# A change to a kernel

A Trainium2 kernel in raw Bass. Each change is traced through the code before it is run; then its result is given, and at the end why.

## The inputs

From the reference program:

~~~python
kernel_name = 'mk_prb_d1_jaxref_r4_01d94d'
~~~

The reference program's inputs, by name, type and shape:

~~~text
L0_attn_x: float32 [2, 2048, 256]
L0_attn_Wq: float32 [256, 256]
L0_attn_bq: float32 [256]
L0_attn_Wk: float32 [256, 256]
L0_attn_bk: float32 [256]
L0_attn_Wv: float32 [256, 256]
L0_attn_bv: float32 [256]
L0_attn_Wu: float32 [256, 256]
L0_attn_bu: float32 [256]
L0_attn_Wo: float32 [256, 256]
L0_attn_bo: float32 [256]
L0_attn_scale: float32 [256]
L0_ffn_Wg: float32 [8, 256]
L0_ffn_ln_scale: float32 [8, 256]
L0_ffn_ln_bias: float32 [8, 256]
L0_ffn_W1: float32 [8, 256, 64]
L0_ffn_b1: float32 [8, 64]
L0_ffn_W2: float32 [8, 64, 256]
L0_ffn_b2: float32 [8, 256]
~~~

## The kernel

This version passes the check below. Parts that the changes do not touch are left out, as marked.

~~~python
import concourse.bass as bass
from concourse import mybir
from contextlib import ExitStack
F32 = mybir.dt.float32
F32R = mybir.dt.float32r
BF16 = mybir.dt.bfloat16
ALU = mybir.AluOpType
ACT = mybir.ActivationFunctionType
AX = mybir.AxisListType
# ... lines 10 to 15 stand in the diff
STEPS = B * T // NT
KT = D // P
HPG = P // DH
MT = NE * HE // P
LN_EPS = 1e-5
RMS_EPS = 1e-8
OFF = -1e30
ENGINES = ("pe", "act", "dve", "pool")
class Counts:
    def __init__(self, me, eng, sems, body=None):
# ... lines 26 to 28 left out
        self.marks = {}
        self.i = None
        self.waited = {}
        self.scaled = {}
    def value(self, sem, count):
        if self.i is None:
            return count
        return self.scaled[sem] + (self.start[sem] + count)
    def wait(self, *names, apart=False):
        issued = False
        for name in names:
            if name not in self.marks:
                continue
            sem, count = self.marks[name]
            if self.me and count > self.waited.get(sem, -10 ** 9):
                self.waited[sem] = count
                if self.i is not None or count > 0:
                    self.eng.wait_ge(self.sems[sem], self.value(sem, count))
                    issued = True
                    if self.me == "sp" and self.i is not None:
                        self.eng.sem_inc(self.apart["sp"], 1)
        if apart and issued and self.me != "sp" and self.i is not None:
            self.eng.sem_inc(self.apart[self.me], 1)
    def op(self, who, issue, after=(), mark=None, apart=False):
        ins = None
        if who == self.me:
            self.wait(*after, apart=apart)
            ins = issue(self.eng)
        if mark:
            if ins is not None:
                ins.then_inc(self.sems[who], 1)
            self.count[who] += 1
            self.marks[mark] = (who, self.count[who])
    def dma(self, who, sem, issue, after=(), n=1):
        if who == self.me:
            self.wait(*after, apart=True)
            for ins in issue(self.eng):
                ins.then_inc(self.sems[sem], 16)
        self.count[sem] += 16 * n
        self.marks[sem] = (sem, self.count[sem])
    def loop(self, times, body):
# ... lines 70 to 78 left out
        self.start, before = dict(self.count), dict(self.count)
        self.count = {n: 0 for n in self.sems}
        if self.body:
            self.marks = {name: (sem, count - per[sem]) for name, (sem, count) in self.body["marks"].items()}
# ... lines 83 to 92 left out
        last = {n: before[n] + (times - 1) * per[n] for n in self.sems}
        self.marks = {name: (sem, count + last[sem]) for name, (sem, count) in self.marks.items()}
        self.count = {n: before[n] + times * per[n] for n in self.sems}
def build(nc, ins, out):
    ctx = ExitStack()
    with ctx:
        def sb(name, shape, dt=F32):
            return ctx.enter_context(nc.sbuf_tensor(name, shape, dt))
        def bank(name):
            return ctx.enter_context(nc.psum_tensor(name, [P, 512], F32))
        ident = sb("ident", [P, P])
        causal = sb("causal", [P, HPG, P])
        diag = sb("diag", [P, KT, P])
        ones = sb("ones", [P, P])
        half_pow = sb("half_pow", [P, CH])
        inv_half_pow = sb("inv_half_pow", [P, CH])
        rank = sb("rank", [P, CH, NE])
        expert_off = sb("expert_off", [P, NE, HE], BF16)
        w_hi = sb("w_hi", [P, KT, 4, D], F32R)
        w_lo = sb("w_lo", [P, KT, 4, D], F32R)
        wo_hi = sb("wo_hi", [P, KT, D], F32R)
        wo_lo = sb("wo_lo", [P, KT, D], F32R)
        w1_hi = sb("w1_hi", [P, KT, NE * HE], F32R)
# ... lines 116 to 130 stand in the diff
        xn_hi = sb("xn_hi", [P, KT, NT], F32R)
        xn_lo = sb("xn_lo", [P, KT, NT], F32R)
        xh_hi = sb("xh_hi", [P, KT, NT], F32R)
        xh_lo = sb("xh_lo", [P, KT, NT], F32R)
        pre = [sb(f"pre{j}", [P, NT]) for j in (0, 1)]
        act_out = [sb(f"act_out{j}", [P, NT]) for j in (0, 1)]
# ... lines 137 to 141 left out
        k_tok = sb("k_tok", [P, CH, D])
        v_tok = sb("v_tok", [P, CH, D])
        energy = [sb(f"energy{c}", [P, KT, 512]) for c in (0, 1)]
        state = [sb(f"state{b}", [P, D]) for b in (0, 1)]
        kv_new = sb("kv_new", [P, D])
# ... lines 147 to 150 left out
        h_hi = sb("h_hi", [P, MT, NT], F32R)
        h_lo = sb("h_lo", [P, MT, NT], F32R)
        ya = sb("ya", [P, KT, NT])
        yf = sb("yf", [P, KT, NT])
        sq = ya
        x_res = sb("x_res", [P, CH, D])
        o = sb("o", [P, CH, D])
# ... lines 158 to 164 stand in the diff
        ssq = sb("ssq", [P, NT])
        stats = [sb(f"stats{j}", [P, CH, 6]) for j in (0, 1)]
        mv = [sb(f"mv{j}", [P, CH, 2]) for j in (0, 1)]
        eps_var = [sb(f"eps_var{j}", [P, CH]) for j in (0, 1)]
        neg_mean = [sb(f"neg_mean{j}", [P, CH]) for j in (0, 1)]
        rstd = [sb(f"rstd{j}", [P, CH]) for j in (0, 1)]
        shift = [sb(f"shift{j}", [P, CH]) for j in (0, 1)]
# ... lines 172 to 180 stand in the diff
        o_bank = [bank(f"att_bank{t}") for t in range(KT)]
        kv_bank = bank("kv_bank")
        dma_sems = ["w_k", "w_v", "w_q", "w_u", "w_o", "w_1", "w_2", "w_small", "x_even", "x_odd", "heads",
                    "res", "store"]
        sems = {n: ctx.enter_context(nc.semaphore(f"s_{n}")) for n in list(ENGINES) + dma_sems}
        apart = {n: ctx.enter_context(nc.semaphore(f"s_apart_{n}")) for n in ("dve", "pool", "sp")}
        x_steps = ins["x"].rearrange("b (i c p) d -> i b p c d", c=CH, p=P)
        out_steps = out.rearrange("b (i c p) d -> i b p c d", c=CH, p=P)
        def f32(ap):
            return ap.bitcast(F32)
        def schedule(c):
            op, dma = c.op, c.dma
            turn = [0]
            def next_bank():
# ... lines 195 to 203 stand in the diff
            def load_x(i, b):
                dma("sp", ("x_even", "x_odd")[b], lambda e: [e.dma_start(x_in[b][:, :, :], x_steps[i, b])],
                    after=(f"xh{b} transposed",))
            def norm(b, j, src, dst, src_ready, dst_free, who):
                def stat(e):
                    for k in range(CH):
                        last = e.bn_stats(stats[j][:, k, :], src[:, k, :])
                    return last
                op("dve", stat, after=src_ready, mark=f"stats{j}")
                def aggr(e):
                    for k in range(CH):
                        last = e.bn_aggr(mv[j][:, k, :], stats[j][:, k, :])
                    return last
                op("dve", aggr, after=(f"stats{j}", f"norm{j} scalars"), mark=f"mv{j}", apart=True)
                op("pool", lambda e: e.tensor_scalar(eps_var[j][:, :], mv[j][:, :, 1], LN_EPS, 1.0, ALU.add, ALU.mult),
                   after=(f"mv{j}",), mark=f"eps_var{j}", apart=True)
                op("pool", lambda e: e.tensor_scalar(neg_mean[j][:, :], mv[j][:, :, 0], -1.0, 1.0, ALU.mult, ALU.mult),
# ... lines 221 to 225 left out
                def apply(e):
                    for k in range(CH):
                        last = e.tensor_scalar(dst[:, k, :], src[:, k, :], rstd[j][:, k:k + 1], shift[j][:, k:k + 1],
# ... lines 229 to 233 left out
            def norm_again(b, who="pool"):
                norm(b, 1, xn, x_in[b], ("norm0 done",), (), who)
                c.marks[f"xh{b} ready"] = c.marks["norm1 done"]
            def transpose_tokens(src, t, name, ready, done=None):
                bk, free = next_bank()
                def go(e):
                    for k in range(CH):
                        last = e.transpose(bk[:, k * P:(k + 1) * P], src[:, k, t * P:(t + 1) * P], ident[:, :])
                    return last
                op("pe", go, after=(ready, free), mark=name)
                return bk, free
            def transpose_xn(t):
                bk, free = transpose_tokens(xn, t, f"xn T{t}", "norm0 done")
                c.marks["xn transposed"] = c.marks[f"xn T{t}"]
                split(xn_hi[:, t, :], xn_lo[:, t, :], bk[:, :], (f"xn T{t}", "projected"), free, f"xnT{t}")
            def transpose_xh(b, t):
                bk, free = transpose_tokens(x_in[b], t, f"xh T{t}", f"xh{b} ready")
                c.marks[f"xh{b} transposed"] = c.marks[f"xh T{t}"]
                split(xh_hi[:, t, :], xh_lo[:, t, :], bk[:, :], (f"xh T{t}", "hidden products"), free, f"xhT{t}")
            def products(bk, passes, first=True, last=True):
                def go(e):
                    for n, (w, x) in enumerate(passes):
                        ins_ = e.matmul(bk, w, x, start=(n == 0), stop=(n == len(passes) - 1))
                    return ins_
                return go
            def three(w_h, w_l, x_h, x_l, tiles):
                out_ = []
                for k in range(tiles):
                    out_ += [(w_h(k), x_h(k)), (w_h(k), x_l(k)), (w_l(k), x_h(k))]
                return out_
            def project(b, what, t):
                wi = "kvqu".index(what)
                j = t
                bk, free = next_bank()
                name = f"{what}{t}"
                rows = slice(t * P, (t + 1) * P)
                op("pe", products(bk[:, :], three(lambda k: w_hi[:, k, wi, rows], lambda k: w_lo[:, k, wi, rows],
                                                  lambda k: xn_hi[:, k, :], lambda k: xn_lo[:, k, :], KT)),
                   after=("xnT0 split", "xnT1 split", free), mark=f"{name} product")
                c.marks["projected"] = c.marks[f"{name} product"]
                op("act", lambda e: e.activation(pre[j][:, :], bk[:, :], ACT.Identity,
                                                 bias=vecs[:, 2 * wi + t:2 * wi + t + 1]),
                   after=(f"{name} product", f"pre{j} used"), mark=f"{name} pre")
                c.marks[free] = c.marks[f"{name} pre"]
                dst = {"k": kT[b], "v": vT, "q": qT[b], "u": uT[b]}[what]
                if what in "kq":
                    op("act", lambda e: e.activation(act_out[j][:, :], pre[j][:, :], ACT.Exp),
                       after=(f"{name} pre",), mark=f"{name} exp")
                    op("dve", lambda e: e.tensor_scalar(pre[j][:, :], pre[j][:, :], -1.0, -1.0, ALU.add, ALU.max),
                       after=(f"{name} exp",), mark=f"{name} linear")
                    op("dve", lambda e: e.scalar_tensor_tensor(dst[:, t, :], act_out[j][:, :], 1.0, pre[j][:, :],
                                                               ALU.min, ALU.add),
                       after=(f"{name} linear",) + ((f"heads",) if what == "q" else ()), mark=f"{name} ready{b}")
                else:
                    op("act", lambda e: e.activation(act_out[j][:, :], pre[j][:, :], ACT.Tanh, scale=0.5),
                       after=(f"{name} pre",), mark=f"{name} tanh")
                    op("dve", lambda e: e.scalar_tensor_tensor(dst[:, t, :], act_out[j][:, :], 1.0, pre[j][:, :],
                                                               ALU.add, ALU.mult),
                       after=(f"{name} tanh",) + (("v in tokens",) if what == "v" else ()), mark=f"{name} ready{b}")
                c.marks[f"pre{j} used"] = c.marks[f"{name} ready{b}"]
            def spread_heads(b, after=()):
                def go(e):
                    return [e.dma_start(q_heads[DH * n:DH * (n + 1), :, n, :], qT[b][DH * n:DH * (n + 1), :, :])
                            for n in range(HPG)]
# ... lines 298 to 305 stand in the diff
                   after=("logits", "logits in tokens"), mark="logit_T")
# ... lines 307 to 341 stand in the diff
                bk, free = next_bank()
                def go(e):
                    for k in (0, 1):
                        for t in range(KT):
                            col = k * D + t * P
                            tok = (2 * half + k) * P
                            last = e.transpose(bk[:, col:col + P], src[:, t, tok:tok + P], ident[:, :])
                    return last
                name = f"{what} T{half}"
                op("pe", go, after=ready + (free,), mark=name)
                c.marks[f"{what} in tokens"] = c.marks[name]
                op("act", lambda e: e.activation(dst[:, 2 * half:2 * half + 2, :].rearrange("p c d -> p (c d)"),
                                                 bk[:, :], ACT.Copy), after=(name,) + dst_free,
                   mark=f"{what}_tok{half}")
                c.marks[free] = c.marks[f"{what}_tok{half}"]
# ... lines 357 to 366 left out
            def attend(b, k):
                for t in range(KT):
                    def go(e, t=t):
                        tok = slice(k * P, (k + 1) * P)
                        e.matmul(o_bank[t][:, tok], state[b][:, t * P:(t + 1) * P], qT[b][:, t, tok],
                                 start=True, stop=False, skip_group_check=True)
                        for n in range(HPG):
                            last = e.matmul(o_bank[t][DH * n:DH * (n + 1), tok],
                                            v_tok[:, k, t * P + DH * n:t * P + DH * (n + 1)],
                                            energy[k % 2][:, t, P * n:P * (n + 1)],
                                            start=False, stop=True, skip_group_check=True,
                                            tile_position=(0, DH * n))
                        return last
                    op("pe", go, after=(f"energy{t} masked", f"state{b}", "v_tok0", "v_tok1", f"att{t} read"),
                       mark=f"att{t}")
                c.marks[f"attended{k % 2}"] = c.marks["att1"]
                def kv(e):
                    for t in range(KT):
                        cols = slice(t * P, (t + 1) * P)
                        last = e.matmul(kv_bank[:, cols], k_tok[:, k, cols], v_tok[:, k, cols],
                                        start=True, stop=True)
                    return last
                op("pe", kv, after=("k_tok0", "k_tok1", "kv masked"), mark="kv")
                op("dve", lambda e: e.tensor_tensor(kv_new[:, :], kv_bank[:, 0:D],
                                                    diag[:, :, :].rearrange("p t n -> p (t n)"), ALU.mult),
                   after=("kv", f"state{b}"), mark="kv masked")
                op("dve", lambda e: e.tensor_tensor(state[b][:, :], state[b][:, :], kv_new[:, :], ALU.add),
                   after=("kv masked", "att1"), mark=f"state{b}")
            def attention_out(b):
                for t in range(KT):
                    op("act", lambda e, t=t: e.activation(sq[:, t, :], o_bank[t][:, :], ACT.Square),
                       after=(f"att{t}", "ya in tokens"), mark=f"sq{t}")
# ... lines 399 to 404 stand in the diff
                                                              ALU.subtract),
# ... lines 406 to 413 stand in the diff
            def inverse_rms():
                bk, free = next_bank()
                def go(e):
                    for k in range(CH):
                        last = e.transpose(bk[:, k * P:(k + 1) * P], ssq[:, k * P:(k + 1) * P], ident[:, :])
                    return last
                op("pe", go, after=("ssq", free), mark="ssq in tokens")
                op("dve", lambda e: e.tensor_scalar(ms[:, :], bk[:, :].rearrange("p (c n) -> p c n", c=CH)[:, :, 0], 1.0 / D, None, ALU.mult),
                   after=("ssq in tokens",), mark="ms")
                c.marks[free] = c.marks["ms"]
                op("pool", lambda e: e.tensor_tensor(rms[:, :], ms[:, :], half_pow[:, :], ALU.pow),
                   after=("ms",), mark="rms")
                op("pool", lambda e: e.tensor_scalar(rms[:, :], rms[:, :], RMS_EPS, 1.0, ALU.add, ALU.mult),
                   after=("rms",), mark="rms eps", apart=True)
                op("dve", lambda e: e.reciprocal(rinv[:, :], rms[:, :]), after=("rms eps",), mark="rinv")
            def attention_product(t):
                bk, free = next_bank()
                cols = slice(t * P, (t + 1) * P)
# ... lines 432 to 436 left out
                c.marks[free] = c.marks[f"ya{t}"]
            def hidden(b, m):
                bk, free = next_bank()
                cols = slice(m * P, (m + 1) * P)
                j = m % 2
                op("pe", products(bk[:, :], three(lambda k: w1_hi[:, k, cols], lambda k: w1_lo[:, k, cols],
# ... lines 443 to 445 left out
                   after=("xhT0 split", "xhT1 split", "off_T", free), mark="hidden products")
                op("act", lambda e: e.activation(h[j][:, :], bk[:, :], ACT.Gelu, bias=h_bias[:, m:m + 1]),
                   after=("hidden products", f"h{j} split"), mark=f"h{j}")
                c.marks[free] = c.marks[f"h{j}"]
                op("dve", lambda e: e.tensor_copy(h_hi[:, m, :], h[j][:, :]),
                   after=(f"h{j}", "expert products"), mark=f"h{j} hi")
                op("pool", lambda e: e.tensor_tensor(h_lo[:, m, :], h[j][:, :], f32(h_hi[:, m, :]), ALU.subtract),
                   after=(f"h{j} hi",), mark=f"h{j} split")
# ... lines 454 to 460 stand in the diff
                c.marks[f"expert products{b}"] = c.marks["expert products"]
                op("act", lambda e: e.activation(yf[:, t, :], bk[:, :], ACT.Identity, bias=vecs[:, 8 + t:9 + t]),
                   after=("expert products", "yf in tokens"), mark=f"yf{t}")
                c.marks[free] = c.marks[f"yf{t}"]
            def load_residual(i, b):
                dma("sp", "res", lambda e: [e.dma_start(x_res[:, :, :], x_steps[i, b])], after=("attention added",))
            def finish(i, b):
                for half in (0, 1):
                    bk, free = next_bank()
                    def tr(src):
                        def go(e):
                            for k in (0, 1):
                                for t in range(KT):
                                    tok = (2 * half + k) * P
                                    last = e.transpose(bk_[:, k * D + t * P:k * D + (t + 1) * P],
                                                       src[:, t, tok:tok + P], ident[:, :])
                            return last
# ... lines 478 to 480 left out
                    def add(e):
                        for k in (0, 1):
                            n = 2 * half + k
                            last = e.scalar_tensor_tensor(o[:, n, :], bk[:, k * D:(k + 1) * D], rinv[:, n:n + 1],
# ... lines 485 to 499 left out
            def tr_at(src, bk, half):
                def go(e):
                    for k in (0, 1):
                        for t in range(KT):
                            tok = (2 * half + k) * P
                            last = e.transpose(bk[:, k * D + t * P:k * D + (t + 1) * P],
                                               src[:, t, tok:tok + P], ident[:, :])
                    return last
                return go
            def constants():
# ... lines 510 to 519 left out
                op("pool", lambda e: e.affine_select(out=expert_off[:, :, :], in_=expert_off[:, :, :],
                                                     compare_op=ALU.is_equal, fill=0.0, base=0,
                                                     pattern=[[-1, NE], [0, HE]], channel_multiplier=1),
# ... lines 523 to 525 left out
                def zeros(e):
                    e.memset(diag[:, :, :], 0.0)
                    e.memset(ones[:, :], 1.0)
                    for n in range(NE):
                        e.memset(rank[:, :, n:n + 1], float(NE - n))
                    for b in (0, 1):
# ... lines 532 to 541 stand in the diff
                def blocks(e):
                    for n in range(HPG):
                        last = e.memset(diag[DH * n:DH * (n + 1), :, DH * n:DH * (n + 1)], 0.5)
# ... lines 545 to 628 stand in the diff
                        for k in range(KT):
# ... lines 630 to 636 stand in the diff
                    op("dve", lambda e, x=x, rows=rows: e.tensor_tensor(
# ... lines 638 to 643 stand in the diff
                ni = i + b
                units = [(w, t) for w in "kvqu" for t in range(KT)]
                load_residual(i, b)
                if norm_next:
                    load_x(i + 1, b)
                for k in range(CH):
                    scores(b, k)
                    if project_next:
                        for w, t in units[2 * k:2 * k + 2]:
                            project(n, w, t)
# ... lines 654 to 656 left out
                    if k == 2 and norm_next:
                        norm_again(b)
                if project_next:
                    gate_logits()
# ... lines 661 to 684 left out
                if project_next:
                    gate_rows(n)
                finish(i, b)
            c.op("act", lambda e: e.preload_act_table(ACT.Exp))
            constants()
# ... lines 690 to 727 stand in the diff
                tick(c.i if c.i is not None else 0, 1)
            c.loop(pairs - 1, body)
            tick(pairs - 1, 0, norm_next=False)
            tick(pairs - 1, 1, project_next=False, norm_next=False)
            if c.me == "sp":
# ... lines 733 to 737 left out
        for me in list(ENGINES) + ["sp"]:
# ... lines 739 to 758 left out
        @block.sync
        def _(eng):
            run("sp", eng)
def kernel(**inputs):
    import numpy as np
# ... lines 764 to 775 stand in the diff
    return result.results[0]["out"]
~~~

## The check

Each version is built for the chip and then run in the instruction-level simulator with its race detector on. The run must end, and the outputs must be finite and agree with the reference within bounds. A version can fail by a data race, a semaphore race, a deadlock, NaN or inf, wrong values, a read of memory that it has not written, or a refusal by the build. The simulator fills memory that was never written with NaN and refuses most reads of bytes that still belong to an earlier tile.

## Change 1, to the kernel above

~~~diff
--- before.py
+++ after.py
@@ -10,6 +10,7 @@
 B, T, D = 2, 2048, 256
 HEADS, DH = 8, 32
 NE, HE = 8, 64
+NE_LO = 32
 P = 128
 CH = 4
 NT = CH * P
@@ -116,15 +117,12 @@
         w1_lo = sb("w1_lo", [P, KT, NE * HE], F32R)
         w2_hi = sb("w2_hi", [P, MT, D], F32R)
         w2_lo = sb("w2_lo", [P, MT, D], F32R)
-        wg_hi = sb("wg_hi", [P, KT, P], F32R)
-        wg_lo = sb("wg_lo", [P, KT, P], F32R)
-        b2_hi = sb("b2_hi", [P, D], F32R)
-        b2_lo = sb("b2_lo", [P, D], F32R)
-        vec_rows = sb("vec_rows", [16, P])
-        vecs = sb("vecs", [P, 16])
-        ln_rows = sb("ln_rows", [NE, 2, D])
-        ln_cols = sb("ln_cols", [P, 2, KT, NE])
-        wg_rows = sb("wg_rows", [NE, D])
+        wg = sb("wg", [P, KT, P], F32R)
+        b2 = sb("b2", [P, D], F32R)
+        cols = sb("cols", [P, 16 + 3 * KT * NE])
+        vecs = cols[:, 0:16]
+        ln_cols = cols[:, 16:16 + 2 * KT * NE].rearrange("p (w k e) -> p w k e", w=2, k=KT)
+        wg_cols = cols[:, 16 + 2 * KT * NE:].rearrange("p (k e) -> p k e", k=KT)
         h_bias = sb("h_bias", [P, MT])
         x_in = [sb(f"x_in{b}", [P, CH, D]) for b in (0, 1)]
         xn = sb("xn", [P, CH, D])
@@ -158,7 +156,8 @@
         off_T = [sb(f"off_T{b}", [P, NT], BF16) for b in (0, 1)]
         on_T = [sb(f"on_T{b}", [P, NT], F32R) for b in (0, 1)]
         logit_T = sb("logit_T", [P, NT])
-        onehot = sb("onehot", [P, CH, NE])
+        onehot = sb("onehot", [P, CH, P])
+        logit = sb("logit", [P, CH, NE])
         hit = sb("hit", [P, CH, NE])
         top = sb("top", [P, CH])
         win = sb("win", [P, CH])
@@ -172,9 +171,9 @@
         ms = sb("ms", [P, CH])
         rms = sb("rms", [P, CH])
         rinv = sb("rinv", [P, CH])
-        w_raw = {"k": energy[0][:, 0, :], "v": energy[0][:, 1, :], "q": energy[1][:, 0, :], "u": energy[1][:, 1, :],
-                 "o": o[:, 0:2, :].rearrange("p c d -> p (c d)")}
-        w1_raw, w2_raw, b2_raw = x_res[:, :, :].rearrange("p c d -> p (c d)"), g[:, :, :], kv_new
+        w_raw = {"k": energy[0][:, 0, :], "v": energy[0][:, 1, :], "q": energy[1][:, 0, :], "u": energy[1][:, 1, :]}
+        w1_raw, w2_raw = x_res[:, :, :].rearrange("p c d -> p (c d)"), g[:, :, :].rearrange("p k n -> p (k n)")
+        wo_raw, b2_raw = o[:, 0:KT, :].rearrange("p c d -> p (c d)"), kv_new
         w1_sc, wo_sc = yf[:, :, :], h[0]
         ring = [bank(f"ring{r}") for r in range(3)]
         e_bank = [bank(f"energy_bank{t}") for t in range(KT)]
@@ -195,9 +194,9 @@
                 r = turn[0] % len(ring)
                 turn[0] += 1
                 return ring[r], f"ring{r} free"
-            def split(dst_hi, dst_lo, src, after, free, name, src_is_scaled=False):
+            def split(dst_hi, dst_lo, src, after, free, name, who="dve"):
                 op("act", lambda e: e.activation(dst_hi, src, ACT.Copy), after=after, mark=f"{name} hi")
-                op("dve", lambda e: e.tensor_tensor(dst_lo, src, f32(dst_hi), ALU.subtract),
+                op(who, lambda e: e.tensor_tensor(dst_lo, src, f32(dst_hi), ALU.subtract),
                    after=(f"{name} hi",), mark=f"{name} split")
                 if free:
                     c.marks[free] = c.marks[f"{name} split"]
@@ -298,8 +297,7 @@
                 dma("sp", "heads", go, after=(f"q0 ready{b}", f"q1 ready{b}", "scores") + after, n=HPG)
             def gate_logits():
                 bk, free = next_bank()
-                op("pe", products(bk[:, :], three(lambda k: wg_hi[:, k, :], lambda k: wg_lo[:, k, :],
-                                                     lambda k: xn_hi[:, k, :], lambda k: xn_lo[:, k, :], KT)),
+                op("pe", products(bk[:, :], [(wg[:, k, :], x[:, k, :]) for k in range(KT) for x in (xn_hi, xn_lo)]),
                    after=("xnT0 split", "xnT1 split", free), mark="logits")
                 c.marks["projected"] = c.marks["logits"]
                 op("act", lambda e: e.activation(logit_T[:, :], bk[:, :], ACT.Copy),
@@ -307,35 +305,40 @@
                 c.marks[free] = c.marks["logit_T"]
             def choose_expert():
                 bk, free = next_bank()
-                lt = bk[:, :].rearrange("p (c n) -> p c n", c=CH)[:, :, 0:NE]
+                parts = bk[:, :].rearrange("p (c n) -> p c n", c=CH)
+                lt = logit[:, :, :]
                 def go(e):
                     for k in range(CH):
                         last = e.transpose(bk[:, k * P:(k + 1) * P], logit_T[:, k * P:(k + 1) * P], ident[:, :])
                     return last
                 op("pe", go, after=("logit_T", free), mark="logits in tokens")
                 wide = [P, CH, NE]
-                op("dve", lambda e: e.tensor_reduce(top[:, :], lt, AX.X, ALU.max), after=("logits in tokens",),
-                   mark="top")
+                op("dve", lambda e: e.tensor_copy(lt, parts[:, :, NE_LO:NE_LO + NE]), after=("logits in tokens",),
+                   mark="logit lo")
+                op("dve", lambda e: e.tensor_tensor(lt, parts[:, :, 0:NE], lt, ALU.add), after=("logit lo",),
+                   mark="logit")
+                c.marks[free] = c.marks["logit"]
+                op("dve", lambda e: e.tensor_reduce(top[:, :], lt, AX.X, ALU.max), after=("logit",), mark="top")
                 op("dve", lambda e: e.tensor_tensor(hit[:, :, :], lt, top[:, :].unsqueeze(2).to_broadcast(wide),
                                                     ALU.is_equal), after=("top",), mark="hit")
-                c.marks[free] = c.marks["hit"]
                 op("dve", lambda e: e.tensor_tensor(hit[:, :, :], hit[:, :, :], rank[:, :, :], ALU.mult),
                    after=("hit",), mark="ranked")
                 op("dve", lambda e: e.tensor_reduce(win[:, :], hit[:, :, :], AX.X, ALU.max), after=("ranked",),
                    mark="win")
-                op("dve", lambda e: e.tensor_tensor(onehot[:, :, :], hit[:, :, :],
-                                                    win[:, :].unsqueeze(2).to_broadcast(wide), ALU.is_equal),
-                   after=("win", "onehot transposed"), mark="onehot")
+                for col in (0, NE_LO):
+                    op("dve", lambda e, col=col: e.tensor_tensor(
+                        onehot[:, :, col:col + NE], hit[:, :, :], win[:, :].unsqueeze(2).to_broadcast(wide),
+                        ALU.is_equal), after=("win", "onehot transposed"), mark="onehot")
             def gate_rows(b):
                 bk, free = next_bank()
                 def go(e):
                     for k in range(CH):
-                        last = e.transpose(bk[0:NE, k * P:(k + 1) * P], onehot[:, k, :], ident[:, :])
+                        last = e.transpose(bk[:, k * P:(k + 1) * P], onehot[:, k, :], ident[:, :])
                     return last
                 op("pe", go, after=("onehot", free), mark="onehot transposed")
                 op("dve", lambda e: e.tensor_scalar(off_T[b][0:NE, :], bk[0:NE, :], -1.0, 1.0, ALU.mult, ALU.add),
                    after=("onehot transposed", "hidden products"), mark="off_T")
-                op("dve", lambda e: e.tensor_copy(on_T[b][0:NE, :], bk[0:NE, :]),
+                op("dve", lambda e: e.tensor_copy(on_T[b][:, :], bk[:, :]),
                    after=(f"expert products{b}",), mark="on_T")
                 c.marks[free] = c.marks["on_T"]
             def to_tokens(src, dst, what, half, ready, dst_free):
@@ -399,6 +402,9 @@
                     op("dve", lambda e, t=t: e.tensor_tensor(g[:, t, :], o_bank[t][:, :], uT[b][:, t, :], ALU.mult),
                        after=(f"sq{t}", f"u{t} ready{b}", f"g{t} split"), mark=f"g{t}")
                     c.marks[f"att{t} read"] = c.marks[f"g{t}"]
+                    if t == KT - 1:
+                        op("pool", lambda e: e.tensor_tensor(sq[:, 0, :], sq[:, 0, :], sq[:, 1, :], ALU.add),
+                           after=("sq0", "sq1"), mark="sq sum")
                     op("dve", lambda e, t=t: e.tensor_copy(g_hi[:, t, :], g[:, t, :]),
                        after=(f"g{t}", "wo products"), mark=f"g{t} hi")
                     op("pool", lambda e, t=t: e.tensor_tensor(g_lo[:, t, :], g[:, t, :], f32(g_hi[:, t, :]),
@@ -406,8 +412,8 @@
                        after=(f"g{t} hi",), mark=f"g{t} split")
             def sum_squares():
                 bk, free = next_bank()
-                op("pe", products(bk[:, :], [(ones[:, :], sq[:, t, :]) for t in range(KT)]),
-                   after=("sq0", "sq1", free), mark="ssq product")
+                op("pe", products(bk[:, :], [(ones[:, :], sq[:, 0, :])]),
+                   after=("sq sum", free), mark="ssq product")
                 op("act", lambda e: e.activation(ssq[:, :], bk[:, :], ACT.Copy),
                    after=("ssq product", "ssq in tokens"), mark="ssq")
                 c.marks[free] = c.marks["ssq"]
@@ -454,7 +460,7 @@
             def expert_product(b, t):
                 bk, free = next_bank()
                 cols = slice(t * P, (t + 1) * P)
-                op("pe", products(bk[:, :], [(b2_hi[:, cols], on_T[b][:, :]), (b2_lo[:, cols], on_T[b][:, :])]
+                op("pe", products(bk[:, :], [(b2[:, cols], on_T[b][:, :])]
                                   + three(lambda k: w2_hi[:, k, cols], lambda k: w2_lo[:, k, cols],
                                           lambda k: h_hi[:, k, :], lambda k: h_lo[:, k, :], MT)),
                    after=("on_T", "h0 split", "h1 split", free), mark="expert products")
@@ -532,10 +538,9 @@
                         e.memset(state[b][:, :], 0.0)
                         e.memset(off_T[b][:, :], 0.0)
                         e.memset(f32(on_T[b][:, :]), 0.0)
-                    e.memset(f32(wg_hi[:, :, :]), 0.0)
-                    e.memset(f32(wg_lo[:, :, :]), 0.0)
-                    e.memset(f32(b2_hi[:, :]), 0.0)
-                    return e.memset(f32(b2_lo[:, :]), 0.0)
+                    e.memset(f32(wg[:, :, :]), 0.0)
+                    e.memset(onehot[:, :, :], 0.0)
+                    return e.memset(f32(b2[:, :]), 0.0)
                 op("dve", zeros, mark="zeros")
                 for b in (0, 1):
                     c.marks[f"state{b}"] = c.marks["zeros"]
@@ -545,84 +550,40 @@
                     return last
                 op("dve", blocks, after=("zeros",), mark="diag")
             def load_weights():
+                dma("act", "w_small", lambda e: [e.dma_start(cols[:, :], ins["cols"])]
+                    + [e.dma_start(b2_raw[row:row + NE, :], ins["b2"]) for row in (0, NE_LO)], n=3)
                 load_x(0, 0)
-                for what in "kvqu":
-                    dma("sp", f"w_{what}", lambda e, what=what: [e.dma_start(
-                        w_raw[what].rearrange("p (a e) -> p a e", a=KT),
-                        ins[f"W{what}"].rearrange("(a p) e -> p a e", p=P))])
-                small = []
-                def go(e):
-                    for r, n in enumerate(("bk", "bv", "bq", "bu", "bo", "scale")):
-                        small.append(e.dma_start(vec_rows[2 * r:2 * r + 2, :], ins[n].rearrange("(r p) -> r p", p=P)))
-                    small.append(e.dma_start(vec_rows[12:16, :], ins["b1"].rearrange("(r m) j -> r (m j)", m=2)))
-                    small.append(e.dma_start(ln_rows[:, 0, :], ins["ln_scale"]))
-                    small.append(e.dma_start(ln_rows[:, 1, :], ins["ln_bias"]))
-                    small.append(e.dma_start(wg_rows[:, :], ins["Wg"]))
-                    small.append(e.dma_start(b2_raw[0:NE, :], ins["b2"]))
-                    return small
-                dma("act", "w_small", go, n=11)
+                for wi, what in enumerate("kvqu"):
+                    dma("sp", f"w_{what}", lambda e, what=what, wi=wi: [e.dma_start(w_raw[what], ins["w_in"][wi])])
                 load_x(0, 1)
-                dma("sp", "w_1", lambda e: [e.dma_start(
-                    w1_raw.rearrange("p (a x j) -> p a x j", a=KT, x=NE)[:, a, :, :],
-                    ins["W1"].rearrange("x (a p) j -> a p x j", p=P)[a]) for a in range(KT)], n=KT)
-                dma("sp", "w_o", lambda e: [e.dma_start(w_raw["o"].rearrange("p (a e) -> p a e", a=KT),
-                                                        ins["Wo"].rearrange("(a p) e -> p a e", p=P))])
-                dma("sp", "w_2", lambda e: [e.dma_start(
-                    w2_raw.rearrange("p a (m d) -> p (a m) d", m=2),
-                    ins["W2"].rearrange("(m x) j d -> (x j) m d", x=2) if False else
-                    ins["W2"].rearrange("x j d -> (x j) d").rearrange("(m p) d -> p m d", p=P))])
-            def turn_small():
-                bk, free = next_bank()
-                ln = bk[:, 16:16 + 2 * KT * NE].rearrange("p (w k e) -> p w k e", w=2, k=KT)
-                wg = bk[:, 64:64 + KT * NE].rearrange("p (k e) -> p k e", k=KT)
-                def go(e):
-                    last = e.transpose(bk[:, 0:16], vec_rows[:, :], ident[0:16, 0:16])
-                    for k in range(KT):
-                        cols = slice(k * P, (k + 1) * P)
-                        for w in (0, 1):
-                            last = e.transpose(ln[:, w, k, :], ln_rows[:, w, cols], ident[0:NE, 0:NE])
-                        last = e.transpose(wg[:, k, :], wg_rows[:, cols], ident[0:NE, 0:NE])
-                    return last
-                op("pe", go, after=("ident", "w_small"), mark="small turned")
-                op("dve", lambda e: e.tensor_copy(vecs[:, :], bk[:, 0:16]), after=("small turned",))
-                op("dve", lambda e: e.tensor_copy(ln_cols[:, :, :, :], ln), mark="small")
-                op("dve", lambda e: e.tensor_copy(wg_hi[:, :, 0:NE], wg), after=("zeros",), mark="wg hi")
-                op("dve", lambda e: e.tensor_tensor(wg_lo[:, :, 0:NE], wg, f32(wg_hi[:, :, 0:NE]), ALU.subtract),
-                   after=("wg hi",), mark="wg")
-                c.marks[free] = c.marks["wg"]
-                op("dve", lambda e: e.tensor_copy(b2_hi[0:NE, :], b2_raw[0:NE, :]), after=("zeros", "w_small"),
-                   mark="b2 hi")
-                op("dve", lambda e: e.tensor_tensor(b2_lo[0:NE, :], b2_raw[0:NE, :], f32(b2_hi[0:NE, :]),
-                                                    ALU.subtract), after=("b2 hi",), mark="b2")
-            def turn_weight(what, k):
-                bk, free = next_bank()
-                raw = w_raw[what].rearrange("p (a e) -> p a e", a=KT)
-                def go(e):
-                    for a in range(KT):
-                        last = e.transpose(bk[:, a * P:(a + 1) * P], raw[:, a, k * P:(k + 1) * P], ident[:, :])
-                    return last
-                name = f"W{what}{k}"
-                op("pe", go, after=("ident", f"w_{what}", free), mark=f"{name} turned")
-                if what == "o":
-                    op("dve", lambda e: e.tensor_scalar(wo_sc[:, 0:D], bk[:, 0:D], vecs[:, 10 + k:11 + k], 0.5,
-                                                        ALU.mult, ALU.mult),
-                       after=(f"{name} turned", "small", f"Wo{k - 1} split"), mark=f"{name} scaled")
-                    c.marks[free] = c.marks[f"{name} scaled"]
-                    split(wo_hi[:, k, :], wo_lo[:, k, :], wo_sc[:, 0:D], (f"{name} scaled",), None, name)
-                else:
-                    wi = "kvqu".index(what)
-                    split(w_hi[:, k, wi, :], w_lo[:, k, wi, :], bk[:, 0:D], (f"{name} turned",), free, name)
+                dma("sp", "w_1", lambda e: [e.dma_start(w1_raw, ins["w_1"])])
+                dma("sp", "w_2", lambda e: [e.dma_start(w2_raw, ins["w_2"])])
+                dma("sp", "w_o", lambda e: [e.dma_start(wo_raw, ins["w_o"])])
+            def small_weights():
+                op("dve", lambda e: e.tensor_copy(wg[:, :, 0:NE], wg_cols), after=("zeros", "w_small"), mark="wg hi")
+                for row in (0, NE_LO):
+                    op("dve", lambda e, row=row: e.tensor_copy(b2[row:row + NE, :], b2_raw[row:row + NE, :]),
+                       mark="b2 hi")
+                op("dve", lambda e: e.tensor_tensor(wg[:, :, NE_LO:NE_LO + NE], wg_cols, f32(wg[:, :, 0:NE]),
+                                                    ALU.subtract), after=("wg hi",), mark="wg")
+                lo = slice(NE_LO, NE_LO + NE)
+                op("dve", lambda e: e.tensor_tensor(b2[lo, :], b2_raw[lo, :], f32(b2[lo, :]), ALU.subtract),
+                   after=("b2 hi",), mark="b2")
+            def input_weight(what):
+                wi = "kvqu".index(what)
+                raw = w_raw[what].rearrange("p (k e) -> p k e", k=KT)
+                split(w_hi[:, :, wi, :], w_lo[:, :, wi, :], raw, (f"w_{what}",), None, f"W{what}")
             def expert_weights():
                 raw1 = w1_raw.rearrange("p (k n) -> p k n", k=KT)
                 for k in range(KT):
-                    op("dve", lambda e, k=k: e.tensor_tensor(
+                    op("pool", lambda e, k=k: e.tensor_tensor(
                         w1_sc[:, k, :].rearrange("p (x j) -> p x j", x=NE),
                         raw1[:, k, :].rearrange("p (x j) -> p x j", x=NE),
                         ln_cols[:, 0, k, :].unsqueeze(2).to_broadcast([P, NE, HE]), ALU.mult),
-                       after=("small", "w_1"), mark=f"W1{k} scaled")
-                    split(w1_hi[:, k, :], w1_lo[:, k, :], w1_sc[:, k, :], (f"W1{k} scaled",), None, f"W1{k}")
-                raw2 = w2_raw.rearrange("p a (m d) -> p (a m) d", m=2)
-                split(w2_hi[:, :, :], w2_lo[:, :, :], raw2, ("w_2",), None, "W2")
+                       after=("w_small", "w_1"), mark=f"W1{k} scaled")
+                    split(w1_hi[:, k, :], w1_lo[:, k, :], w1_sc[:, k, :], (f"W1{k} scaled",), None, f"W1{k}", "pool")
+                raw2 = w2_raw.rearrange("p (m d) -> p m d", m=MT)
+                split(w2_hi[:, :, :], w2_lo[:, :, :], raw2, ("w_2",), None, "W2", "pool")
                 bk, free = next_bank()
                 def go(e):
                     for m in range(MT):
@@ -630,7 +591,7 @@
                             last = e.matmul(bk[:, 2 * m:2 * m + 2], raw1[:, k, m * P:(m + 1) * P],
                                             ln_cols[:, 1, k, 2 * m:2 * m + 2], start=(k == 0), stop=(k == KT - 1))
                     return last
-                op("pe", go, after=("small", "w_1", free), mark="ln_bias product")
+                op("pe", go, after=("w_small", "w_1", free), mark="ln_bias product")
                 pairs = bk[:, 0:2 * MT].rearrange("p (m x) -> p m x", x=2)
                 for x in (0, 1):
                     rows = slice(HE * x, HE * (x + 1))
@@ -638,6 +599,13 @@
                         h_bias[rows, :], pairs[rows, :, x], vecs[rows, 12:16], ALU.add),
                        after=("ln_bias product",), mark="h_bias")
                 c.marks[free] = c.marks["h_bias"]
+            def output_weight():
+                for k in range(KT):
+                    op("dve", lambda e, k=k: e.tensor_scalar(wo_sc[:, k * D:(k + 1) * D], wo_raw[:, k * D:(k + 1) * D],
+                                                             vecs[:, 10 + k:11 + k], 0.5, ALU.mult, ALU.mult),
+                       after=("w_o", "w_small"), mark="Wo scaled")
+                split(wo_hi[:, :, :], wo_lo[:, :, :], wo_sc[:, :].rearrange("p (k e) -> p k e", k=KT),
+                      ("Wo scaled",), None, "Wo")
             def tick(i, b, project_next=True, norm_next=True):
                 n = 1 - b
                 turn[0] = 0
@@ -690,38 +658,34 @@
             load_weights()
             norm_x(0, "dve")
             norm_again(0, "dve")
+            small_weights()
             op("pool", lambda e: e.memset(q_heads[:, :, :, :], 0.0), mark="q_heads 0")
-            turn_small()
             for what in "kv":
-                for k in range(KT):
-                    turn_weight(what, k)
+                input_weight(what)
             transpose_xn(0)
             transpose_xn(1)
             for what in "qu":
-                for k in range(KT):
-                    turn_weight(what, k)
+                input_weight(what)
             for w in "kvqu":
                 for t in range(KT):
                     project(0, w, t)
                 if w == "k":
                     norm_x(1)
-                if w == "v":
-                    norm_again(1)
             gate_logits()
             spread_heads(0, ("q_heads 0",))
+            norm_again(1)
+            transpose_xh(0, 0)
+            transpose_xh(0, 1)
             choose_expert()
+            expert_weights()
+            output_weight()
             transpose_xn(0)
             transpose_xn(1)
             for half in (0, 1):
                 to_tokens(kT[0], k_tok, "k", half, ("k0 ready0", "k1 ready0"), ())
             for half in (0, 1):
                 to_tokens(vT, v_tok, "v", half, ("v0 ready0", "v1 ready0"), ())
-            transpose_xh(0, 0)
-            transpose_xh(0, 1)
             gate_rows(0)
-            expert_weights()
-            for k in range(KT):
-                turn_weight("o", k)
             pairs = STEPS // 2
             def body():
                 tick(c.i if c.i is not None else 0, 0)
@@ -764,12 +728,25 @@
     import concourse.bacc as bacc
     from concourse.bass_utils import run_bass_kernel_spmd
     nc = bacc.Bacc("TRN2", target_bir_lowering=False, num_devices=1)
+    a = {name.replace("L0_attn_", "").replace("L0_ffn_", ""): np.asarray(v) for name, v in inputs.items()}
+    def by_feature(w):
+        return w.T.reshape(KT, P, -1).transpose(1, 0, 2)
+    vecs = np.concatenate([a[n].reshape(-1) for n in ("bk", "bv", "bq", "bu", "bo", "scale", "b1")]).reshape(16, P)
+    laid = {
+        "x": a["x"],
+        "w_in": np.stack([by_feature(a[f"W{n}"]).reshape(P, -1) for n in "kvqu"]),
+        "w_o": by_feature(a["Wo"]).reshape(P, -1),
+        "w_1": by_feature(a["W1"].transpose(0, 2, 1).reshape(NE * HE, D)).reshape(P, -1),
+        "w_2": a["W2"].reshape(MT, P, D).transpose(1, 0, 2).reshape(P, -1),
+        "b2": a["b2"],
+        "cols": np.concatenate([vecs.T] + [by_feature(a[n]).reshape(P, -1) for n in ("ln_scale", "ln_bias", "Wg")],
+                               axis=1),
+    }
     arrays, ins = {}, {}
-    for name, value in inputs.items():
-        a = np.ascontiguousarray(value)
-        short = name.replace("L0_attn_", "").replace("L0_ffn_", "")
-        arrays[f"in_{short}"] = a
-        ins[short] = nc.dram_tensor(f"in_{short}", a.shape, mybir.dt.from_np(a.dtype), kind="ExternalInput").ap()
+    for name, value in laid.items():
+        arrays[f"in_{name}"] = np.ascontiguousarray(value)
+        ins[name] = nc.dram_tensor(f"in_{name}", value.shape, mybir.dt.from_np(value.dtype),
+                                   kind="ExternalInput").ap()
     out = nc.dram_tensor("out", (B, T, D), F32, kind="ExternalOutput").ap()
     build(nc, ins, out)
     result = run_bass_kernel_spmd(nc, [arrays], core_ids=[0])
~~~

### Trace

1. The hunks, in order.
- `NE_LO = 32` added.
- `wg`, `b2` replace the hi/lo pairs; `cols` [128, 64] holds `vecs`, `ln_cols`, `wg_cols`.
- `onehot` grows to [128, 4, 128]; `logit` is new.
- `wo_raw` is named on `o`; `w2_raw` is flattened.
- `split` takes `who`.
- `gate_logits` uses four matmuls.
- `choose_expert` adds hi and lo logits and frees the ring bank at "logit".
- `gate_rows` transposes and copies 128 rows.
- Pool adds `sq[:,1]` into `sq[:,0]`; `sum_squares` waits "sq sum".
- `expert_product` uses one `b2` matmul.
- `zeros` covers `wg`, `onehot`, `b2`.
- `load_weights` loads host-laid arrays ("w_small", n=3); `turn_small` and `turn_weight` go; `small_weights`, `input_weight`, `output_weight` come; expert weight work moves to Pool.
- The prologue is reordered; `kernel` lays out the arrays.

2. Shapes and counts. KT = 2, NT = 512, MT = 4. `cols` is 16 + 48 = 64 wide; the host joins 16 + 3×16 columns. The host `vecs` has 6×256 + 512 = 2048 = 16×128 values in the old row order. `by_feature(W)[p,k,e] = W[e, k*128+p]`, which is what the old transpose produced. For `W1` [8, 256, 64] the result at `[p,k,x*64+j]` is `W1[x,k*128+p,j]`, as the old DMA. `W2.reshape(MT,P,D)` matches `(m p) d`. "w_small" has 1 + 2 = 3 DMAs, n=3, target 48. "w_1" is one DMA with n=1, target 16. The counts agree.

3. The stacked hi/lo algebra. `wg` columns 0:8 hold hi, 32:40 lo, the rest zero from `zeros`. Four matmuls give rows 0:8 = hi·x and rows 32:40 = lo·x; their sum lands in `logit`. The add reads one PSUM input and one SBUF input, which is legal. `onehot` is written at columns 0:8 and 32:40; `on_T` rows match `b2` rows 0:8 (hi) and 32:40 (lo). `b2[lo]` and `b2_raw[lo]` both start at partition 32, the same quadrant. `b2_raw` rows read are the rows the two DMAs write. The values follow.

4. Waits lost with `turn_weight` and `turn_small`: PE on "ident", "w_small", "w_*"; DVE "small". Is the first PE instruction ordered after `ident`? `transpose_tokens` waits `(ready, free)` only, here "norm0 done" from DVE. The line that makes `ident` is among those left out. DVE's `apply` depends on Pool scalars such as `eps_var`, which come after `constants()` in Pool's stream; the chain is only partly printed, so this stays open as a lesser risk.

5. Does ACT see `vecs` before `bias=vecs[:, 0:1]`? `small_weights` has DVE wait "w_small" at 48. ACT's "k0 pre" waits "k0 product", which waits "xnT0 split", a DVE mark after "wg hi". That chain closes it. It also covers `w_lo` "Wk split", an earlier DVE mark. For q and u, "Wq split" and "Wu split" are DVE marks after "xnT1 split". PE's "q0 product" waits a ring free mark. With the ring sequence xnT0→0, xnT1→1, k0→2, k1→0, v0→1, v1→2, q0→0, the mark is "k1 pre" on ACT. "k1 pre" waits `pre1 used`, unmarked at that point, and "k1 product". That product waits "xnT0 split" as free. So nothing in that chain names a DVE count at or past "Wq split".

6. Following step 5. ACT's order is: Wk hi, Wv hi, xnT0 hi, xnT1 hi, Wq hi, Wu hi, k0 pre, k0 exp, k1 pre, k1 exp, v0 pre. PE's waits: v0 product on ring 1 free = "xnT1 split"; v1 product on ring 2 free = "k0 pre"; q0 product on ring 0 free = "k1 pre". ACT's DVE waits up to "k1 pre" are none directly. So `w_hi[..q..]` is ordered through ACT, but `w_lo[:, :, 2, :]`, written by DVE at "Wq split", is read by q0's matmuls with PE knowing DVE only up to "xnT1 split". In the old code `turn_small` took ring 0 and eight turns cycled the ring: turn q0, q1, u0, u1 each set `free` to their DVE split mark, so the k0, k1, v0 products waited on "Wq1 split", "Wu0 split", "Wu1 split", and q0 by way of turn u1's own ring wait. The new `input_weight` passes `free=None`, so those waits are gone. The only other call between these products is `norm_x(1)`, and `norm` as printed issues nothing on PE. The DVE write of `w_lo` for q and the PE read in "q0 product" have no ordering chain.

7. The same for u. q1 waits ring 1 free = "v0 pre", which waits `pre0 used` = "k0 ready0", a DVE mark after "Wu split". So q1, u0, u1 are ordered; only q0 is exposed. In time DVE would likely finish "Wq split" long before, since four twelve-pass... six-matmul products run first, so values would likely be right; the fault is the missing order, on every schedule.

8. "sq sum". Pool waits "sq0", "sq1"; PE waits "sq sum". The next tick's ACT write of `sq` waits "ya in tokens", and `ya` aliases `sq`. The write of `ya{t}` is in left-out lines, so its order after "ssq product" is not shown; it follows later PE products in the printed structure.

9. Ring release at "logit". The lo copy completes before the add, which waits "logit lo", so both bank readers precede the mark. Rewrites of `logit` follow earlier DVE reads through "win". The two `onehot` writes are disjoint; the mark names the second. `on_T` copy has no direct wait on "onehot transposed", but `off_T` just ahead on DVE has it.

10. Moved expert work on Pool. `w1_sc` is `yf`; Pool waits "w_small", "w_1"; ACT hi waits "scaled"; Pool lo waits hi. `hidden` waits "off_T", a DVE mark, and a ring mark; Pool's "W1k split" and "W2 split" are reached only through left-out lines. `load_residual` overwrites `w1_raw` after "attention added", unmarked at the first tick in the printed prologue, unless the loop's carried marks apply; previously SP's order rested on left-out lines as well. `g` (w2_raw) is rewritten by DVE after `g{t} split`; whether Pool has finished reading it by the first tick rests on the loop's left-out lines. These are further possible races, met later.

11. `output_weight`: `wo_sc = h[0]` is 512 wide, two 256-column writes, then split after "Wo scaled". `h0` is rewritten by ACT after "hidden products", which waits "off_T", a DVE mark after "Wo split". That closes.

12. Weighing. Shapes, counts and operands raise no refusal in the printed lines, and space changes little. The first fault is the unordered DVE write of `w_lo` for q against PE's "q0 product", present on every schedule in the prologue; the Pool-side exposures of step 10 rank behind it. The forecast is a data race report.

Verdict before the run: it fails with a data race (chance of passing: 12 in 100).

### Result

The version failed with a data race.

~~~text
RaceCondition: Single-core race (core 0)
READ(w_lo) without proper synchronization with prior op WRITE(w_lo) which is DVE instruction #57, but this READ is only synchronized with DVE instructions through #56.
Prior Instruction I-2041 : DVE TensorTensor wait:S[s_act]>=5 out=[dt.float32r@w_lo_set+512:[[2048, 128], [1024, 2], [1, 256]]] in=[dt.float32@energy1_set:[[1024, 128], [1, 512]], dt.float32@w_hi_set+512:[[2048, 128], [1024, 2], [1, 256]]] op=AluOpType.subtract  update:S[s_dve]++1
Current Instruction I-91 :  PE Matmult out=[dt.float32@ring0_set:[[512, 128], [1, 512]]] in=[dt.float32r@xn_hi_set:[[1024, 128], [1, 512]], dt.float32r@w_lo_set+512:[[2048, 128], [1, 128]]] start_tensor_calc=False stop_tensor_calc=False tile_size=(128, 128) tile_position=(0, 0) 
~~~

## Trying a fix

Step 6 found this fault. Column offset 512 in `w_lo` is index 2, q. DVE #57 is "Wq split"; PE's q0 matmul knows DVE only through #56, "xnT1 split". A prologue wait on each weight's split is missing. Pool's "W2 split" likewise needs a printed wait before `hidden`.

~~~diff
--- before.py
+++ after.py
@@ -261,5 +261,5 @@
                     out_ += [(w_h(k), x_h(k)), (w_h(k), x_l(k)), (w_l(k), x_h(k))]
                 return out_
-            def project(b, what, t):
+            def project(b, what, t, after=()):
                 wi = "kvqu".index(what)
                 j = t
@@ -269,5 +269,5 @@
                 op("pe", products(bk[:, :], three(lambda k: w_hi[:, k, wi, rows], lambda k: w_lo[:, k, wi, rows],
                                                   lambda k: xn_hi[:, k, :], lambda k: xn_lo[:, k, :], KT)),
-                   after=("xnT0 split", "xnT1 split", free), mark=f"{name} product")
+                   after=("xnT0 split", "xnT1 split", free) + after, mark=f"{name} product")
                 c.marks["projected"] = c.marks[f"{name} product"]
                 op("act", lambda e: e.activation(pre[j][:, :], bk[:, :], ACT.Identity,
@@ -330,5 +330,5 @@
                         onehot[:, :, col:col + NE], hit[:, :, :], win[:, :].unsqueeze(2).to_broadcast(wide),
                         ALU.is_equal), after=("win", "onehot transposed"), mark="onehot")
-            def gate_rows(b):
+            def gate_rows(b, after=()):
                 bk, free = next_bank()
                 def go(e):
@@ -336,5 +336,5 @@
                         last = e.transpose(bk[:, k * P:(k + 1) * P], onehot[:, k, :], ident[:, :])
                     return last
-                op("pe", go, after=("onehot", free), mark="onehot transposed")
+                op("pe", go, after=("onehot", free) + after, mark="onehot transposed")
                 op("dve", lambda e: e.tensor_scalar(off_T[b][0:NE, :], bk[0:NE, :], -1.0, 1.0, ALU.mult, ALU.add),
                    after=("onehot transposed", "hidden products"), mark="off_T")
@@ -669,5 +669,5 @@
             for w in "kvqu":
                 for t in range(KT):
-                    project(0, w, t)
+                    project(0, w, t, (f"W{w} split",))
                 if w == "k":
                     norm_x(1)
@@ -686,5 +686,5 @@
             for half in (0, 1):
                 to_tokens(vT, v_tok, "v", half, ("v0 ready0", "v1 ready0"), ())
-            gate_rows(0)
+            gate_rows(0, ("W2 split",))
             pairs = STEPS // 2
             def body():
~~~

Each prologue product now waits its own weight's DVE split, which itself follows the ACT write. "W2 split" is Pool's last expert-weight operation, so PE's wait covers `w1_lo` and `w2_lo`, and "off_T" carries it to DVE before `g` is rewritten. Nothing these waits need comes from a later PE operation, and no counts or memory change. The remaining risk is a hidden race at loop entry, where carried marks rest on left-out lines. Chance of passing: 76 in 100.

The patched version passed the check.

The run confirms the patched version as a whole, not on a chip. It cures the q0 fault but over-orders. "A prologue wait on each weight's split is missing" is false: k, v and u were covered. For k and v the added names issue no wait at all, because `wait` skips a count at or below the "xnT1 split" that PE has already waited for. That Pool's "W2 split" "needs" a wait guessed at left-out lines; it gives up overlap of `gate_rows(0)` with Pool's weight work. A wait on "Wq split" alone would be narrower; it was not run.

## Why change 1 failed

The rule is in the Trainium skill, "Trainium Architecture — The Big Picture": engines run in parallel and synchronize only through semaphores. An ACT mark on the high half therefore says nothing about DVE's later write of the low half.

Before the change, k0's ring wait named "Wq1 split". PE runs in order, so q0, which comes later, was covered as well. The hazard is real on a chip; wrong values would need DVE to lag behind four products (not run).

The trace in hindsight. Steps 5 and 6 decided it: the ring order that puts q0 behind "k1 pre" holds on recount. Step 6 is wrong to credit q0's old cover to the ring wait of turn u1: that wait named only "Wq0 split", while q0 reads both `k` slices. The wait of k0 on "Wq1 split", before q0 in PE's order, covered both.

Steps 4, 8 and 10 rested on left-out lines, step 6 on the unprinted `norm_x`, and step 7's "values would likely be right" was a timing guess.

The patched version keeps the code doubted in steps 4 and 8 (`ident`, `ya` over `sq`), and the race detector reported nothing there. Step 10's races, `g` over `w2_raw` among them, were never reported; as the patched version also waits for "W2 split", its pass does not show whether they existed.

To carry over. When a change removes a stage that took banks from a ring, list the buffer-ready orders that its bank-free marks carried to later matmuls. Then check, product by product, that the wait chain still reaches the last writer of each weight half.
